# A change to a kernel

A Trainium2 kernel in raw Bass. Each change is traced through the code before it is run; then its result is given, and at the end why.

## The inputs

From the reference program:

~~~python
kernel_name = 'mk_adj_preln_d4_adj_256_8a90e8'
~~~

The reference program's inputs, by name, type and shape:

~~~text
x: float32 [2708, 256]
adj: float32 [2708, 2708]
L0_gnn_W: float32 [256, 256]
L0_gnn_a: float32 [512, 1]
L0_gnn_w_ih: float32 [768, 256]
L0_gnn_w_hh: float32 [768, 256]
L0_gnn_b_ih: float32 [768]
L0_gnn_b_hh: float32 [768]
L1_gnn_W: float32 [256, 256]
L2_gnn_W1: float32 [64, 256]
L2_gnn_W2: float32 [64, 64]
L2_gnn_W3: float32 [64, 256]
L2_gnn_U1: float32 [2, 256, 256]
L2_gnn_U2: float32 [2, 256, 256]
L2_gnn_ln_g: float32 [256]
L2_gnn_ln_b: float32 [256]
L3_gnn_W1: float32 [256, 32]
L3_gnn_W2: float32 [32, 256, 256]
L3_gnn_b: float32 [32, 256]
~~~

## The kernel

This version passes the check below. Parts that the changes do not touch are left out, as marked.

~~~python
import concourse.bass as bass
from concourse import mybir
from contextlib import ExitStack
F32 = mybir.dt.float32
F16 = mybir.dt.float16
BF16 = mybir.dt.bfloat16
F8 = mybir.dt.float8e4
I32 = mybir.dt.int32
ALU = mybir.AluOpType
ACT = mybir.ActivationFunctionType
AX = mybir.AxisListType
N, D = 2708, 256
T = -(-N // 128)
# ... lines 14 to 35 left out
def pipelined(eng, stages, count=T):
    deepest = max(lag for lag, _ in stages)
    first = deepest + deepest % 2 + 2
    pairs = (count - first) // 2
    def step(s):
        for lag, f in stages:
            if 0 <= s - lag < count:
                f(s - lag, (s - lag) % 2)
    for s in range(first):
        step(s)
    with eng.Fori(0, pairs, 1) as i:
        for u in range(2):
            for lag, f in stages:
                f(i * 2 + (first + u - lag), (first + u - lag) % 2)
    for s in range(first + 2 * pairs, count + deepest):
        step(s)
class Chain:
    def __init__(self, eng, sem, base=0):
        self.eng, self.sem, self.base, self.n = eng, sem, base, 0
    def __call__(self, instruction):
        self.n += 1
        instruction.then_inc(self.sem, 1)
        self.eng.wait_ge(self.sem, self.base + self.n)
class Steps:
    def __init__(self, eng, sem):
        self.eng, self.sem, self.n = eng, sem, 0
    def __call__(self, instruction):
        self.n += 1
        instruction.then_inc(self.sem, 1)
        return self.n
    def after(self, k=None):
        self.eng.wait_ge(self.sem, k or self.n)
def reuse(eng, sem, t, per=1, buffers=2):
    if not (isinstance(t, int) and t < buffers):
        eng.wait_ge(sem, t * per + (1 - buffers) * per)
def moved(eng, sem, t, k):
    eng.wait_ge(sem[k], t * 8 + (16 - 8 * k))
def reuse_moved(eng, sem, t, k):
    if not (isinstance(t, int) and t < 2):
        eng.wait_ge(sem[k], t * 8 - 8 * k)
def cols(a, t, width=D, off=0, n=None):
    return a[:, bass.ds(t * width + off, n or width)]
def hi(a, t, off=0, n=D):
    return cols(a, t, 2 * D, off, n)
def lo(a, t, off=0, n=D):
    return cols(a, t, 2 * D, D + off, n)
class Core:
    def __init__(self, nc, ctx):
        self.nc = nc
        sb = self.sb = lambda name, shape, dt=F32, c=ctx: c.enter_context(nc.sbuf_tensor(name, shape, dt))
        self.X = sb("X", [128, T * D])
        self.H = sb("H", [128, T * D])
        self.HL = sb("HL", [128, T * 2 * D], F16)
        self.idf = sb("idf", [128, 128])
        self.idh = sb("idh", [128, 128], F16)
        self.onesh = sb("onesh", [128, 1], F16)
        self.deg = sb("deg", [128, T])
        self.dinv = sb("dinv", [128, T])
        self.rdeg1 = sb("rdeg1", [128, T])
        self.bank = [ctx.enter_context(nc.psum_tensor(f"bank{b}", [128, BANK], F32)) for b in range(8)]
        self.fences = {e: ctx.enter_context(nc.semaphore(n)) for n, e in
                       (("act_fence", nc.scalar), ("pe_fence", nc.tensor), ("dve_fence", nc.vector),
                        ("pool_fence", nc.gpsimd))}
    def fence(self, eng):
        eng.sem_inc(self.fences[eng], 1)
def constants(core, x):
    nc = core.nc
    with nc.cleanup_on_exit(), ExitStack() as ctx:
        x_loaded = nc.alloc_semaphore("x_loaded")
        zeroed = nc.alloc_semaphore("zeroed")
        block = ctx.enter_context(nc.Block())
        @block.sync
        def _(sp):
            sp.dma_start(core.X[:].rearrange("p (t f) -> p t f", t=T),
                         x.rearrange("(t p) f -> p t f", p=128)).then_inc(x_loaded, 16)
            sp.wait_ge(x_loaded, 16)
        @block.gpsimd
        def _(pool):
            pool.memset(core.idf[:], 0.0).then_inc(zeroed, 1)
            pool.memset(core.idh[:], 0.0).then_inc(zeroed, 1)
            pool.memset(core.onesh[:], 1.0)
            pool.wait_ge(zeroed, 2)
            for m in (core.idf, core.idh):
                pool.affine_select(out=m[:], in_=m[:], compare_op=ALU.not_equal, fill=1.0, base=0,
                                   pattern=[[-1, 128]], channel_multiplier=1)
def rsqrt_vector(dve, root_ready, chain, v, r, root, a, b):
    dve.wait_ge(root_ready, 1)
    c = Chain(dve, chain)
    c(dve.reciprocal(a[:], root[:]))
    c(dve.tensor_tensor(b[:], a[:], a[:], ALU.mult))
    c(dve.tensor_tensor(b[:], b[:], v[:], ALU.mult))
    c(dve.tensor_scalar(b[:], b[:], -0.5, 1.5, ALU.mult, ALU.add))
    c(dve.tensor_tensor(r[:], a[:], b[:], ALU.mult))
def layernorm(core, name, src, relu=True, parts=False, scale_rows=None, affine=None, x_kept=None):
    nc, X, H, HL = core.nc, core.X, core.H, core.HL
    with nc.cleanup_on_exit(), ExitStack() as ctx:
        sem = {k: nc.alloc_semaphore(f"{name}_{k}")
# ... lines 133 to 139 stand in the diff
        if affine:
            gb = [sb(n, [128, D]) for n in ("g", "b")]
        block = ctx.enter_context(nc.Block())
        if affine:
            @block.sync
            def _(sp):
                for a, dram in zip(gb, affine):
                    sp.dma_start(a[:], dram.partition_broadcast(128)).then_inc(sem["affine_loaded"], 16)
                sp.dma_start(X[:].rearrange("p (t f) -> p t f", t=T),
                             x_kept.rearrange("(t p) f -> p t f", p=128)).then_inc(sem["affine_loaded"], 16)
# ... lines 150 to 164 stand in the diff
            dve.scalar_tensor_tensor(out=nmr[:], in0=m[:, 0, :], scalar=-1.0, in1=rstd[:],
                                     op0=ALU.mult, op1=ALU.mult).then_inc(sem["scales_ready"], 1)
            def split(t, k):
                reuse(dve, sem["lo_done"], t)
                dve.wait_ge(sem["rows_done"], t + 1)
                if scale_rows is None:
                    dve.tensor_scalar(u[k][:], cols(H, t), SH, None, ALU.mult).then_inc(sem["scaled"], 1)
                else:
                    dve.tensor_scalar(u[k][:], cols(H, t), cols(scale_rows, t, 1), SH,
                                      ALU.mult, ALU.mult).then_inc(sem["scaled"], 1)
            def low(t, k):
                dve.wait_ge(sem["hi_done"], t + 1)
                dve.tensor_tensor(lo(HL, t), u[k][:], hi(HL, t), ALU.subtract).then_inc(sem["lo_done"], 1)
            def scale_and_add(t, k):
                dve.wait_ge(sem["rows_done"], t + 1)
                c = Chain(dve, sem["affine_steps"], t * 2)
                c(dve.tensor_tensor(cols(H, t), cols(H, t), gb[0][:], ALU.mult))
                c(dve.tensor_tensor(cols(H, t), cols(H, t), gb[1][:], ALU.add))
                dve.tensor_tensor(cols(X, t), cols(X, t), cols(H, t), ALU.add)
            if affine:
                dve.wait_ge(sem["affine_loaded"], 48)
                pipelined(dve, [(0, scale_and_add)])
            if parts:
                pipelined(dve, [(0, split), (1, low)])
        @block.scalar
        def _(act):
            act.wait_ge(sem["var_ready"], 1)
            act.activation(root[:], ve[:], ACT.Sqrt).then_inc(sem["root_ready"], 1)
            act.wait_ge(sem["scales_ready"], 1)
            def rows(t, k):
                act.activation(cols(H, t), cols(src, t), ACT.Relu if relu else ACT.Identity,
                               bias=cols(nmr, t, 1), scale=cols(rstd, t, 1)).then_inc(sem["rows_done"], 1)
            def high(t, k):
                act.wait_ge(sem["scaled"], t + 1)
                core.fence(act)
                act.activation(hi(HL, t), u[k][:], ACT.Copy).then_inc(sem["hi_done"], 1)
            pipelined(act, [(0, rows), (1, high)] if parts else [(0, rows)])
def load_weight(sp, sem, dst, dram, rows=128):
    sp.dma_start(dst[:].rearrange("p (c n) -> p c n", n=dram.shape[1]),
                 dram.rearrange("(c p) n -> p c n", p=rows)).then_inc(sem, 16)
def transpose_parts(pe, ps, HL, t, idh):
    for c in range(2):
        pe.matmul(ps[:, c * 128:c * 128 + 128], hi(HL, t, c * 128, 128), idh[:], start=True, stop=False)
        last = pe.matmul(ps[:, c * 128:c * 128 + 128], lo(HL, t, c * 128, 128), idh[:],
                         start=False, stop=True)
    return last
def times_weight(pe, ps, xT, w, n=D, off=0, width=None, start=True, stop=True):
    width = width or n
    for c in range(2):
        last = pe.matmul(ps, xT[:, c * 128:c * 128 + 128], w[:, c * width + off:c * width + off + n],
                         start=start and c == 0, stop=stop and c == 1)
    return last
def attention_features(core, HLw, S, dB, dpB, dmin, W, a):
    nc, HL, idh = core.nc, core.HL, core.idh
    xt_bank, wh_bank = core.bank[0:2], core.bank[2:4]
    with nc.cleanup_on_exit(), ExitStack() as ctx:
        sem = lambda n: nc.alloc_semaphore(f"wh_{n}")
        loaded, xt_ready, xT_ready, wh_ready, hi_done, scores, scored, rep_ready, dB_done, tail, stored = (
            sem(n) for n in ("loaded", "xt_ready", "xT_ready", "wh_ready", "hi_done", "scores", "scored",
                             "rep_ready", "dB_done", "tail", "dB_ready"))
        sb = lambda n, s, d=F32: core.sb(f"wh_{n}", s, d, ctx)
        Wsb, aB = sb("W", [128, 2 * D]), sb("a", [128, 2 * D])
        xT = [sb(f"xT{k}", [128, D]) for k in range(2)]
        scr, sd = sb("scr", [128, 2 * D]), sb("sd", [128, 4])
        dcol, rep = sb("dcol", [128, T]), sb("rep", [128, NP])
        block = ctx.enter_context(nc.Block())
        @block.sync
        def _(sp):
            load_weight(sp, loaded, Wsb, W)
            sp.dma_start(aB[:], a.partition_broadcast(128)).then_inc(loaded, 16)
            sp.wait_ge(loaded, 32)
        @block.tensor
        def _(pe):
            pe.wait_ge(loaded, 32)
            def transposes(t, k):
                reuse(pe, xT_ready, t)
                transpose_parts(pe, xt_bank[k], HL, t, idh).then_inc(xt_ready, 1)
            def product(t, k):
                reuse(pe, scores, t, 2)
                pe.wait_ge(xT_ready, t + 1)
                times_weight(pe, wh_bank[k][:, 0:D], xT[k], Wsb).then_inc(wh_ready, 1)
            pipelined(pe, [(0, transposes), (1, product)])
# ... lines 247 to 255 left out
        def _(act):
# ... lines 257 to 260 left out
            def high(t, k):
                act.wait_ge(wh_ready, t + 1)
                core.fence(act)
                act.activation(hi(HLw, t), wh_bank[k][:, 0:D], ACT.Copy, scale=SH).then_inc(hi_done, 1)
            pipelined(act, [(0, evacuate), (1, high)])
# ... lines 266 to 270 left out
        def _(dve):
            dve.wait_ge(loaded, 32)
            def rest(t, k):
# ... lines 274 to 283 left out
                dve.tensor_copy(S[:, bass.ds(t, 1)], sd[:, 2 * k:2 * k + 1]).then_inc(scored, 1)
                dve.tensor_copy(dcol[:, bass.ds(t, 1)], sd[:, 2 * k + 1:2 * k + 2]).then_inc(scored, 1)
            pipelined(dve, [(0, rest)])
# ... lines 287 to 333 left out
def gat_gru(core, HLw, S, dpB, dmin, adj, adjT8, w_ih, w_hh, b_ih, b_hh):
    nc, X, H = core.nc, core.X, core.H
    p_bank, (a_bank, pv_bank, xt_bank, rz_bank, n_bank) = core.bank[0:3], core.bank[3:8]
    with nc.cleanup_on_exit(), ExitStack() as ctx:
        sem = lambda n: nc.alloc_semaphore(f"gat_{n}")
        sb = lambda n, s, d=F32: core.sb(f"gat_{n}", s, d, ctx)
        loaded, bias_sum, padded = sem("loaded"), sem("bias_sum"), sem("padded")
        adj_loaded, a8_stored = ([sem(f"{n}{k}") for k in range(2)] for n in ("adj_loaded", "a8_stored"))
        masked, small, exp_done, merged, p_ready, rs_ready = (
            sem(n) for n in ("masked", "small", "exp_done", "merged", "p_ready", "rs_ready"))
        pT_ready, hi_done, lo_done = sem("pT_ready"), sem("hi_done"), sem("lo_done")
        aT_ready, a8_done = sem("aT_ready"), sem("a8_done")
        pv_ready, hp_ready, xt_ready, xT_ready, gates_ready, gates_read = (
            sem(n) for n in ("pv_ready", "hp_ready", "xt_ready", "xT_ready", "gates_ready", "gates_read"))
        rz_done, reset_h, pre_n, n_done, gru_steps, updated = (
            sem(n) for n in ("rz_done", "reset_h", "pre_n", "n_done", "gru_steps", "updated"))
        wih, whh = sb("wih", [128, 6 * D]), sb("whh", [128, 6 * D])
        bi, bh = sb("bi", [128, 3 * D]), sb("bh", [128, 3 * D])
        A = [sb(f"A{k}", [128, NP]) for k in range(2)]
        P = [sb(f"P{k}", [128, NP]) for k in range(2)]
        E2 = sb("E2", [128, N])
        PhT = [core.HL[:, k * NP:(k + 1) * NP] for k in range(2)]
        PlT = [core.HL[:, (2 + k) * NP:(3 + k) * NP] for k in range(2)]
        a8 = [sb(f"a8{k}", [128, NP], F8) for k in range(2)]
        sm = sb("sm", [128, 16])
        rs = sb("rs", [128, 2])
        hp = [sb(f"hp{k}", [128, D]) for k in range(2)]
        hc = [sb(f"hc{k}", [128, D]) for k in range(2)]
        xT = [sb(f"xT{k}", [128, 2 * D]) for k in range(2)]
        rz = [sb(f"rz{k}", [128, 2 * D]) for k in range(2)]
        hn = [sb(f"hn{k}", [128, D]) for k in range(2)]
        inn = [sb(f"in{k}", [128, D]) for k in range(2)]
        sk = lambda k, j: sm[:, 8 * k + j:8 * k + j + 1]
        block = ctx.enter_context(nc.Block())
        @block.sync
        def _(sp):
            load_weight(sp, loaded, wih, w_ih)
            load_weight(sp, loaded, whh, w_hh)
            sp.dma_start(bi[:], b_ih.partition_broadcast(128)).then_inc(loaded, 16)
            sp.dma_start(bh[:], b_hh.partition_broadcast(128)).then_inc(loaded, 16)
            def load(t, k):
                reuse(sp, p_ready, t)
                reuse(sp, aT_ready, t, NCH)
                sp.dma_start(A[k][:], adj[bass.ds(t * 128, 128), :]).then_inc(adj_loaded[k], 16)
            def store(t, k):
                sp.wait_ge(a8_done, t * NCH + NCH)
                sp.dma_start(adjT8[bass.ds(t * 128, 128), :], a8[k][:].bitcast(F16)).then_inc(a8_stored[k], 16)
            pipelined(sp, [(0, load), (2, store)])
            for t in (T - 2, T - 1):
                moved(sp, a8_stored, t, t % 2)
        @block.gpsimd
        def _(pool):
            for k in range(2):
                pool.memset(P[k][:, N:NP], 0.0).then_inc(padded, 1)
        @block.vector
        def _(dve):
            dve.wait_ge(loaded, 64)
            dve.tensor_tensor(bi[:, 0:2 * D], bi[:, 0:2 * D], bh[:, 0:2 * D], ALU.add).then_inc(bias_sum, 1)
            dve.wait_ge(bias_sum, 1)
            def mask(t, k):
                reuse(dve, pT_ready, t, NCH)
                moved(dve, adj_loaded, t, k)
                c = Chain(dve, small, t * 7)
                core.fence(dve)
                c(dve.tensor_copy(sk(k, 0), S[:, bass.ds(t, 1)]))
                core.fence(dve)
                c(dve.tensor_tensor_reduce(out=P[k][:, 0:N], in0=A[k][:, 0:N], in1=dpB[:, 0:N], scale=1.0,
                                           scalar=0.0, op0=ALU.mult, op1=ALU.max, accum_out=sk(k, 1)))
                c(dve.tensor_tensor(sk(k, 2), sk(k, 0), dmin[:, 0:1], ALU.add))
                c(dve.tensor_tensor(sk(k, 3), sk(k, 2), sk(k, 1), ALU.add))
                c(dve.scalar_tensor_tensor(out=sk(k, 4), in0=sk(k, 3), scalar=SLOPE, in1=sk(k, 3),
                                           op0=ALU.mult, op1=ALU.max))
                c(dve.tensor_tensor(sk(k, 5), sk(k, 2), sk(k, 4), ALU.subtract))
                c(dve.scalar_tensor_tensor(out=sk(k, 6), in0=sk(k, 2), scalar=SLOPE, in1=sk(k, 4),
                                           op0=ALU.mult, op1=ALU.subtract))
            def probabilities(t, k):
                dve.wait_ge(exp_done, t * 2 + 2)
                dve.tensor_tensor(P[k][:, 0:N], P[k][:, 0:N], E2[:], ALU.max).then_inc(merged, 1)
                dve.wait_ge(merged, t + 1)
                dve.scalar_tensor_tensor(out=P[k][:, 0:N], in0=P[k][:, 0:N], scalar=1.0, in1=A[k][:, 0:N],
                                         op0=ALU.mult, op1=ALU.mult, accum_out=sk(k, 7)).then_inc(p_ready, 1)
            def lows(t, k):
# ... lines 416 to 428 stand in the diff
                dve.tensor_tensor(rz[k][:], rz_bank[:], bi[:, 0:2 * D], ALU.add).then_inc(gates_read, 1)
                dve.tensor_tensor(inn[k][:], n_bank[:, 0:D], bi[:, 2 * D:], ALU.add).then_inc(gates_read, 1)
                dve.tensor_tensor(hn[k][:], n_bank[:, D:], bh[:, 2 * D:], ALU.add).then_inc(gates_read, 1)
            def candidate(t, k):
                dve.wait_ge(rz_done, t + 1)
                dve.scalar_tensor_tensor(out=hn[k][:], in0=rz[k][:, 0:D], scalar=1.0, in1=hn[k][:],
                                         op0=ALU.add, op1=ALU.mult).then_inc(reset_h, 1)
                dve.wait_ge(reset_h, t + 1)
                dve.scalar_tensor_tensor(out=inn[k][:], in0=hn[k][:], scalar=0.5, in1=inn[k][:],
                                         op0=ALU.mult, op1=ALU.add).then_inc(pre_n, 1)
            def update(t, k):
                dve.wait_ge(n_done, t + 1)
                c = Chain(dve, gru_steps, t * 3)
                c(dve.tensor_tensor(hn[k][:], cols(H, t), inn[k][:], ALU.subtract))
                c(dve.scalar_tensor_tensor(out=hn[k][:], in0=rz[k][:, D:], scalar=1.0, in1=hn[k][:],
                                           op0=ALU.add, op1=ALU.mult))
# ... lines 445 to 452 stand in the diff
                reuse(act, merged, t, buffers=1)
                act.wait_ge(small, t * 7 + 7)
                act.activation(E2[:], P[k][:, 0:N], ACT.Exp, bias=sk(k, 6), scale=SLOPE).then_inc(exp_done, 1)
                act.activation(P[k][:, 0:N], P[k][:, 0:N], ACT.Exp, bias=sk(k, 5)).then_inc(exp_done, 1)
            def transposed(t, k):
                def adjacency(n, b, m):
                    act.wait_ge(aT_ready, t * NCH + n + 1)
                    core.fence(act)
                    act.activation(a8[k][:, b * 128:(b + m) * 128], a_bank[:, 0:m * 128], ACT.Copy,
                                   saturate=False).then_inc(a8_done, 1)
                reuse(act, pv_ready, t)
                reuse_moved(act, a8_stored, t, k)
                high_parts(act, p_bank, PhT[k], pT_ready, hi_done, t, adjacency)
            def features(t, k):
                reuse(act, gates_ready, t)
                act.wait_ge(xt_ready, t + 1)
                act.activation(xT[k][:], xt_bank[:], ACT.Copy).then_inc(xT_ready, 1)
            def sigmoids(t, k):
                act.wait_ge(gates_read, t * 3 + 3)
                act.activation(rz[k][:], rz[k][:], ACT.Tanh, scale=0.5).then_inc(rz_done, 1)
# ... lines 473 to 479 stand in the diff
            pe.wait_ge(loaded, 64)
            def transposes(t, k):
                def adjacency(n, b, m):
                    if not (isinstance(t, int) and t * NCH + n < 1):
                        pe.wait_ge(a8_done, t * NCH + n)
                    for j in range(m):
                        last = pe.transpose(a_bank[:, j * 128:j * 128 + 128],
                                            A[k][:, (b + j) * 128:(b + j) * 128 + 128], core.idf[:])
                    last.then_inc(aT_ready, 1)
                pe.wait_ge(p_ready, t + 1)
                transpose_rows(pe, p_bank, P[k], core.idf, lo_done, pT_ready, t, adjacency)
            def product(t, k):
                reuse(pe, hp_ready, t, 3, buffers=1)
                pe.wait_ge(lo_done, t * NCH + NCH)
                pe.wait_ge(a8_done, t * NCH + NCH)
                core.fence(pe)
                probabilities_times(pe, pv_bank[:, 0:D], PhT[k], PlT[k], HLw)
                for j in range(T):
                    last = pe.matmul(pv_bank[:, D:D + 1], a8[k][:, j * 128:j * 128 + 128], core.onesh[:],
                                     start=j == 0, stop=j == T - 1)
                last.then_inc(pv_ready, 1)
            def features(t, k):
                reuse(pe, xT_ready, t, buffers=1)
                pe.wait_ge(hp_ready, t * 3 + 3)
                for j, a in enumerate((hp[k], hp[k], hc[k], hc[k])):
                    last = pe.transpose(xt_bank[:, j * 128:j * 128 + 128],
                                        a[:, j % 2 * 128:j % 2 * 128 + 128], core.idf[:])
                last.then_inc(xt_ready, 1)
            def gates(t, k):
                reuse(pe, gates_read, t, 3, buffers=1)
                pe.wait_ge(xT_ready, t + 1)
                x_hp, x_h = xT[k][:, 0:D], xT[k][:, D:]
                times_weight(pe, rz_bank[:], x_hp, wih, 2 * D, 0, 3 * D, stop=False)
                times_weight(pe, rz_bank[:], x_h, whh, 2 * D, 0, 3 * D, start=False)
                times_weight(pe, n_bank[:, 0:D], x_hp, wih, D, 2 * D, 3 * D)
                times_weight(pe, n_bank[:, D:], x_h, whh, D, 2 * D, 3 * D).then_inc(gates_ready, 1)
            pipelined(pe, [(1, transposes), (3, features), (2, product), (3, gates)])
def degrees(core):
    nc, deg = core.nc, core.deg
    with nc.cleanup_on_exit(), ExitStack() as ctx:
        root_ready, newton, step = (nc.alloc_semaphore(f"deg_{n}") for n in ("root", "newton", "step"))
        root, a, b = (core.sb(f"deg_{n}_sb", [128, T], F32, ctx) for n in ("root", "a", "b"))
        block = ctx.enter_context(nc.Block())
        @block.scalar
        def _(act):
            act.activation(root[:], deg[:], ACT.Sqrt).then_inc(root_ready, 1)
        @block.vector
        def _(dve):
            c = Chain(dve, step)
            c(dve.tensor_scalar(a[:], deg[:], 1.0, None, ALU.add))
            c(dve.reciprocal(core.rdeg1[:], a[:]))
            rsqrt_vector(dve, root_ready, newton, deg, core.dinv, root, a, b)
def gcn(core, adjT8, W):
    nc, X, HL = core.nc, core.X, core.HL
    y_bank, t_bank, o_bank = core.bank[0:2], core.bank[2:4], core.bank[4:6]
    with nc.cleanup_on_exit(), ExitStack() as ctx:
        sem = lambda n: nc.alloc_semaphore(f"gcn_{n}")
        sb = lambda n, s, d=F32: core.sb(f"gcn_{n}", s, d, ctx)
        a8_loaded = [sem(f"a8_loaded{k}") for k in range(2)]
        loaded, y_ready, y_done, yt_ready, yT_ready, o_ready, added = (
            sem(n) for n in ("loaded", "y_ready", "y_done", "yt_ready", "yT_ready", "o_ready", "added"))
        Wsb = sb("W", [128, 2 * D])
        a8 = [sb(f"a8{k}", [128, NP], F8) for k in range(2)]
        y, yT = [sb(f"y{k}", [128, D]) for k in range(2)], [sb(f"yT{k}", [128, D]) for k in range(2)]
        block = ctx.enter_context(nc.Block())
        @block.sync
        def _(sp):
            load_weight(sp, loaded, Wsb, W)
            def load(t, k):
                reuse(sp, y_ready, t)
                sp.dma_start(a8[k][:].bitcast(F16), adjT8[bass.ds(t * 128, 128), :]).then_inc(a8_loaded[k], 16)
            pipelined(sp, [(0, load)])
        @block.tensor
        def _(pe):
            pe.wait_ge(loaded, 16)
            def product(t, k):
                reuse(pe, y_done, t)
                moved(pe, a8_loaded, t, k)
                core.fence(pe)
                adjacency_times(pe, y_bank[k][:, 0:D], a8[k], HL).then_inc(y_ready, 1)
# ... lines 560 to 570 left out
            pipelined(pe, [(0, product), (1, transposes), (2, weight)])
        @block.scalar
        def _(act):
# ... lines 574 to 577 left out
            pipelined(act, [(1, evacuate)])
        @block.vector
        def _(dve):
            def scale(t, k):
                reuse(dve, yt_ready, t)
                dve.wait_ge(y_ready, t + 1)
                dve.tensor_scalar(y[k][:], y_bank[k][:, 0:D], cols(core.dinv, t, 1), None,
                                  ALU.mult).then_inc(y_done, 1)
            def add(t, k):
                dve.wait_ge(o_ready, t + 1)
                dve.tensor_tensor(cols(X, t), cols(X, t), o_bank[k][:, 0:D], ALU.add).then_inc(added, 1)
            pipelined(dve, [(0, scale), (2, add)])
def keys(core, name, src, kT, W3, x_kept=None):
    nc = core.nc
    t_bank, k_bank = core.bank[0:2], core.bank[2:4]
    with nc.cleanup_on_exit(), ExitStack() as ctx:
        sem = lambda n: nc.alloc_semaphore(f"{name}_{n}")
# ... lines 595 to 607 left out
        def _(pe):
            pe.wait_ge(loaded, 16)
            def transposes(t, k):
                reuse(pe, xT_ready, t)
                transpose_parts(pe, t_bank[k], src, t, core.idh).then_inc(xt_ready, 1)
# ... lines 613 to 619 left out
            pipelined(pe, [(0, transposes), (1, product)])
        @block.scalar
        def _(act):
# ... lines 623 to 626 left out
            pipelined(act, [(0, evacuate)])
        @block.vector
        def _(dve):
            def keep(t, k):
                dve.wait_ge(k_ready, t + 1)
                dve.tensor_scalar(kT[:, bass.ds(t * 128, 128)], k_bank[k][0:DA, 0:128], 1.0, None,
                                  ALU.mult).then_inc(k_done, 1)
            pipelined(dve, [(0, keep)])
def diffusion_step(core, name, srcA, srcF, dstA, dstF, kT, adjT8, W1, W2, U1, U2):
# ... lines 636 to 638 left out
    with nc.cleanup_on_exit(), ExitStack() as ctx:
        sem = lambda n: nc.alloc_semaphore(f"{name}_{n}")
        sb = lambda n, s, d=F32: core.sb(f"{name}_{n}", s, d, ctx)
# ... lines 642 to 645 left out
        search, verified, extra, exact, flag, p_ready = (
            sem(n) for n in ("search", "verified", "extra", "exact", "flag", "p_ready"))
# ... lines 648 to 681 left out
        def _(sp):
# ... lines 683 to 686 left out
            def load(p, q):
                for j in range(2):
                    t = p * 2 + j
                    reuse(sp, pv_ready, t)
                    sp.dma_start(a8[j][:].bitcast(F16),
                                 adjT8[bass.ds(t * 128, 128), :]).then_inc(a8_loaded[j], 16)
            pipelined(sp, [(1, load)], T // 2)
        @block.gpsimd
        def _(pool):
# ... lines 696 to 699 left out
            def guess(p, q):
# ... lines 701 to 703 left out
                core.fence(pool)
# ... lines 705 to 724 left out
                core.fence(pool)
            pipelined(pool, [(0, guess)], T // 2)
        @block.tensor
        def _(pe):
            pe.wait_ge(loaded, 64)
            pe.wait_ge(padded, 3)
            def multiply(p, q):
                for j in range(2):
                    t = p * 2 + j
                    pe.wait_ge(p_ready, t + 1)
# ... lines 735 to 738 left out
                    core.fence(pe)
# ... lines 740 to 752 left out
            def logits(p, q):
                for j in range(2):
# ... lines 755 to 763 left out
                    core.fence(pe)
# ... lines 765 to 771 left out
            pipelined(pe, [(0, logits), (2, multiply)], T // 2)
        @block.scalar
        def _(act):
# ... lines 775 to 777 left out
            def products(t):
                act.wait_ge(taken, t * 2 + 2)
                if dstA is not None:
                    core.fence(act)
# ... lines 782 to 792 left out
            def logits(p, q):
                reuse(act, p_ready, p, 2)
# ... lines 795 to 826 left out
            pipelined(act, [(0, logits), (2, multiply_first), (0, exponentials), (2, multiply_between),
                            (0, guess), (2, multiply_last)], T // 2)
        @block.vector
        def _(dve):
            def lows(t, j):
                low_parts(dve, p_bank, PhT, PlT, hi_done, lo_done, t)
            def take(t, j):
# ... lines 834 to 839 left out
                dve.tensor_scalar(vf[:], f_bank[:, 0:D], cols(core.rdeg1, t, 1), None,
# ... lines 841 to 846 left out
            def update(t, j):
                dve.wait_ge(u_ready, t + 1)
                dve.tensor_tensor(cols(H, t), cols(H, t), pv_bank[:, D:], ALU.add).then_inc(u_added, 1)
# ... lines 850 to 868 left out
            def search_round(s, q, n, top):
# ... lines 870 to 892 left out
                if n:
                    s(dve.reciprocal(recip[:], diff[:, 2:4]))
# ... lines 895 to 1003 left out
            def top_p(p, q, others):
                dve.wait_ge(exp_done, p * 4 + 4)
                core.fence(dve)
# ... lines 1007 to 1029 left out
                core.fence(dve)
# ... lines 1031 to 1055 left out
                dve.reciprocal(rk[:, 0:2], need[:]).then_inc(p_ready, 2)
                dve.wait_ge(p_ready, p * 2 + 2)
# ... lines 1058 to 1060 left out
            def step(p, q, search=True, last=True, first=True, leftover=True):
                def others(n):
                    before = (p - 1) * 2
                    if n == 1 and leftover:
                        update(before - 1, 1)
                    if n == 3 and last:
                        lows(before, 0)
# ... lines 1068 to 1071 left out
                    if n == 5 and last:
                        update(before, 0)
                        lows(before + 1, 1)
# ... lines 1075 to 1081 left out
            def largest(p, q):
                for j in range(2):
                    t = p * 2 + j
                    dve.wait_ge(l_done, t * NL + NL)
                    core.fence(dve)
# ... lines 1087 to 1097 left out
            update(2 * G - 1, 1)
def filters(core, X3, W1, W2, b):
# ... lines 1100 to 1102 left out
    with nc.cleanup_on_exit(), ExitStack() as ctx:
        sem = lambda n: nc.alloc_semaphore(f"fil_{n}")
        sb = lambda n, s, d=F32: core.sb(f"fil_{n}", s, d, ctx)
# ... lines 1106 to 1134 left out
        def _(dve):
# ... lines 1136 to 1141 left out
            def lows(t, k):
# ... lines 1143 to 1162 left out
            def bias(t, k):
                dve.wait_ge(nb_ready, t + 1)
                dve.tensor_scalar(cols(H, t), n_bank[k][:, D:], 1.0, None, ALU.mult).then_inc(nb_done, 1)
            pipelined(dve, [(2, bias), (2, weigh), (3, low), (0, lows)])
        @block.scalar
        def _(act):
# ... lines 1169 to 1171 left out
            def features(t, k):
# ... lines 1173 to 1181 left out
            def high(t, k):
                act.wait_ge(scaled, t + 1)
                core.fence(act)
                act.activation(hi(X3, t), acc[k][:], ACT.Copy).then_inc(x_hi, 1)
            pipelined(act, [(0, features), (1, nodes), (2, high)])
        @block.tensor
        def _(pe):
# ... lines 1189 to 1216 left out
            pipelined(pe, [(0, transposes), (1, nodes), (2, bias), (2, products)])
def gather(core, X3, adjT8, out):
    nc, X, H = core.nc, core.X, core.H
    with nc.cleanup_on_exit(), ExitStack() as ctx:
        sem = lambda n: nc.alloc_semaphore(f"out_{n}")
# ... lines 1222 to 1227 left out
        def _(sp):
            def load(t, k):
                reuse(sp, ready, t)
                sp.dma_start(a8[k][:].bitcast(F16), adjT8[bass.ds(t * 128, 128), :]).then_inc(a8_loaded[k], 16)
            def store(t, k):
                sp.wait_ge(finished, t + 1)
                sp.dma_start(out[bass.ds(t * 128, 128), :], y[k][:]).then_inc(stored[k], 16)
            pipelined(sp, [(0, load), (2, store)])
# ... lines 1236 to 1238 left out
        def _(pe):
            def product(t, k):
                reuse(pe, summed, t)
                moved(pe, a8_loaded, t, k)
                core.fence(pe)
                adjacency_times(pe, core.bank[k][:, 0:D], a8[k], X3).then_inc(ready, 1)
            pipelined(pe, [(0, product)])
        @block.vector
        def _(dve):
            def add(t, k):
                reuse_moved(dve, stored, t, k)
                dve.wait_ge(ready, t + 1)
                dve.scalar_tensor_tensor(out=y[k][:], in0=core.bank[k][:, 0:D], scalar=1 / SX,
                                         in1=cols(H, t), op0=ALU.mult, op1=ALU.add).then_inc(summed, 1)
                dve.wait_ge(summed, t + 1)
                dve.scalar_tensor_tensor(out=y[k][:], in0=y[k][:], scalar=0.0, in1=cols(X, t),
                                         op0=ALU.max, op1=ALU.add).then_inc(finished, 1)
            pipelined(dve, [(0, add)])
# ... lines 1257 to 1259 left out
        core = Core(nc, whole)
# ... lines 1261 to 1265 left out
            S, dmin, dpB = (core.sb(n, [128, m], F32, ctx) for n, m in (("S", T), ("dmin", 1), ("dpB", NP)))
# ... lines 1267 to 1325 left out
~~~

## The check

Each version is built for the chip and then run in the instruction-level simulator with its race detector on. The run must end, and the outputs must be finite and agree with the reference within bounds. A version can fail by a data race, a semaphore race, a deadlock, NaN or inf, wrong values, a read of memory that it has not written, or a refusal by the build. The simulator fills memory that was never written with NaN and refuses most reads of bytes that still belong to an earlier tile. The race detector takes semaphore waits and drains, with what follows from them, as order. Queue order serves between TensorE's matmuls and transposes, except in the row-tile case below; on another engine it does not order a compute instruction's write after an earlier compute instruction's read, whatever the distance. It also counts as data races, when nothing orders them, two engines on one PSUM bank and 32-partition quadrant, reads included; two matmuls from different row tiles of one tiling mode into one bank and quadrant; and two Pool instructions in which different Q7 cores both read or both write the same 16 partitions, the cores being counted from each operand's start partition. A wait on an engine's compute instruction covers its earlier compute instructions. Most reads of SBUF or PSUM bytes last written under another tensor's name are refused, padding included.

## Change 1, to the kernel above

~~~diff
--- before.py
+++ after.py
@@ -133,7 +133,7 @@
                for k in ("stats_done", "aggregated", "var_ready", "root_ready", "newton", "scales_ready",
                          "rows_done", "scaled", "hi_done", "lo_done", "affine_loaded", "affine_steps")}
         sb = lambda n, s, d=F32: core.sb(f"{name}_{n}", s, d, ctx)
-        stats, mv2 = sb("stats", [128, 2, 6]), sb("mv2", [128, 2, 2])
+        stats = sb("stats", [128, T * 6])
         mv = sb("mv", [128, T * 2])
         ve, rstd, nmr, root, ta, tb = (sb(n, [128, T]) for n in ("ve", "rstd", "nmr", "root", "ta", "tb"))
         u = [sb(f"u{k}", [128, D]) for k in range(2)]
@@ -150,15 +150,12 @@
         @block.vector
         def _(dve):
             def statistics(t, k):
-                dve.bn_stats(stats[:, k, :], cols(src, t)).then_inc(sem["stats_done"], 1)
-                dve.wait_ge(sem["stats_done"], t + 1)
-                core.fence(dve)
-                dve.bn_aggr(mv2[:, k, :], stats[:, k, :]).then_inc(sem["aggregated"], 1)
-                dve.wait_ge(sem["aggregated"], t * 2 + 1)
-                dve.tensor_scalar(mv[:, bass.ds(t * 2, 2)], mv2[:, k, :], 1.0, None,
-                                  ALU.mult).then_inc(sem["aggregated"], 1)
+                dve.bn_stats(cols(stats, t, 6), cols(src, t)).then_inc(sem["stats_done"], 1)
             pipelined(dve, [(0, statistics)])
-            dve.wait_ge(sem["aggregated"], 2 * T)
+            dve.wait_ge(sem["stats_done"], T)
+            for t in range(T):
+                dve.bn_aggr(mv[:, 2 * t:2 * t + 2], stats[:, 6 * t:6 * t + 6]).then_inc(sem["aggregated"], 1)
+            dve.wait_ge(sem["aggregated"], T)
             m = mv[:].rearrange("p (t s) -> p s t", s=2)
             dve.tensor_scalar(ve[:], m[:, 1, :], EPS, None, ALU.add).then_inc(sem["var_ready"], 1)
             rsqrt_vector(dve, sem["root_ready"], sem["newton"], ve, rstd, root, ta, tb)
@@ -416,13 +413,14 @@
                 low_parts(dve, p_bank, PhT[k], PlT[k], hi_done, lo_done, t)
             def take_product(t, k):
                 reuse(dve, xt_ready, t)
-                dve.reciprocal(rs[:, k:k + 1], sk(k, 7)).then_inc(rs_ready, 1)
                 dve.wait_ge(rs_ready, t + 1)
                 dve.tensor_copy(hc[k][:], cols(H, t)).then_inc(hp_ready, 1)
                 dve.wait_ge(pv_ready, t + 1)
                 dve.tensor_scalar(hp[k][:], pv_bank[:, 0:D], rs[:, k:k + 1], 1 / (SP * SH),
                                   ALU.mult, ALU.mult).then_inc(hp_ready, 1)
                 dve.tensor_copy(core.deg[:, bass.ds(t, 1)], pv_bank[:, D:D + 1]).then_inc(hp_ready, 1)
+            def row_scale(t, k):
+                dve.reciprocal(rs[:, k:k + 1], sk(k, 7)).then_inc(rs_ready, 1)
             def gates(t, k):
                 reuse(dve, updated, t)
                 dve.wait_ge(gates_ready, t + 1)
@@ -445,8 +443,8 @@
                 c(dve.scalar_tensor_tensor(out=hn[k][:], in0=hn[k][:], scalar=0.5, in1=inn[k][:],
                                            op0=ALU.mult, op1=ALU.add))
                 dve.tensor_tensor(cols(X, t), cols(X, t), hn[k][:], ALU.add).then_inc(updated, 1)
-            pipelined(dve, [(0, mask), (1, lows), (2, take_product), (0, probabilities),
-                            (5, update), (4, candidate), (3, gates)])
+            pipelined(dve, [(3, take_product), (0, mask), (1, row_scale), (6, update), (4, gates), (1, lows),
+                            (5, candidate), (0, probabilities)])
         @block.scalar
         def _(act):
             def exps(t, k):
@@ -473,7 +471,7 @@
             def tanh(t, k):
                 act.wait_ge(pre_n, t + 1)
                 act.activation(inn[k][:], inn[k][:], ACT.Tanh).then_inc(n_done, 1)
-            pipelined(act, [(0, exps), (1, transposed), (3, features), (4, tanh), (3, sigmoids)])
+            pipelined(act, [(1, transposed), (3, features), (0, exps), (4, sigmoids), (5, tanh)])
         @block.tensor
         def _(pe):
             pe.wait_ge(padded, 2)
~~~

### Trace

1. The hunks, in diff order.
 - Hunk 1: `stats` becomes [128, T*6] and `mv2` goes.
 - Hunk 2: `statistics` keeps only `bn_stats`, one 6-column slot per tile. An unrolled run of `bn_aggr` writes `mv`, and the final `aggregated` wait drops from 2T to T.
 - Hunk 3: in `gat_gru`, the reciprocal that writes `rs[:, k]` from `sk(k, 7)` moves out of `take_product` into a new `row_scale`.
 - Hunk 4: the DVE stage list becomes take_product 3, mask 0, row_scale 1, update 6, gates 4, lows 1, candidate 5, probabilities 0.
 - Hunk 5: the ACT stage list becomes transposed 1, features 3, exps 0, sigmoids 4, tanh 5.

2. Sizes. N = 2708 gives T = 22. `stats` holds 132 fp32 = 528 bytes per partition, where 48 + 16 bytes stood. The growth is under half a KiB.

3. Does the layernorm still order its statistics? Tile 0 writes columns 0-5, tile 10 writes 60-65, tile 21 writes 126-131. All are disjoint, so no wait is needed between them. `dve.wait_ge(sem["stats_done"], T)` asks for 22, the sum of all 22 increments. Each `bn_aggr` then reads 6 finished columns and writes `mv[:, 2t:2t+2]`, mean then variance, as `m[:, 0, :]` and `m[:, 1, :]` expect. The 22 `aggregated` increments meet the wait for T before `ve` reads `mv`. ACT starts `rows` only after `scales_ready`, so in-place writes to `src` come after all the reads. Each statistics wait asks for the full total, so it needs every increment. This part holds.

4. Loop geometry in `gat_gru`. On DVE, deepest = 6, so first = 8, pairs = 7, and the loop covers steps 8 to 21. The tail is steps 22 to 27. Step s runs take_product(s-3), mask(s), row_scale(s-1), update(s-6), gates(s-4), lows(s-1), candidate(s-5), probabilities(s). ACT has deepest = 5 and first = 8 as well, with tail steps 22 to 26.

5. Can the new orders deadlock? Take step 12.
 - DVE take_product(9) needs `pv_ready` 10, from PE product(9) in PE step 11. That sits behind PE transposes(10), which needs lows(10) of DVE step 11, and features(8), which needs take_product(8) of DVE step 11. All are earlier on DVE.
 - mask(12) needs the pT chunks of tile 10, from PE step 11.
 - update(6) needs tanh(6) of ACT step 11, fed by candidate(6) of DVE step 11.
 - gates(8) needs PE gates(8) of step 11. That needs ACT features(8) of step 11 and `gates_read` of tile 7, from DVE step 11.
 - lows(11) needs ACT transposed(11), first in ACT step 12, and PE transposes(11). Apart from the `lo_done` of earlier chunks of lows(11) itself, both follow only work fed by DVE step 11, p_ready 12 included.
 - candidate(7) needs sigmoids(7) of ACT step 11.
 - probabilities(12) needs exps(12). Ahead of it on ACT stands features(9), which needs PE features(9), itself needing take_product(9), already issued in this step.
 Every edge points backwards, so no cycle appears.

6. Slots of the other buffers.
 - PlT: lows(11) overwrites slot 1, last read by product(9). The `pv_ready` 10 wait in take_product(9) opens the same step.
 - rz, inn, hn: gates(8) reuses slot 0 of tile 6 and waits `updated` >= 7. update(6) runs just before it and supplies that.
 - hc and hp: `reuse(dve, xt_ready, t)` waits for features(t-2).
 - `pv_bank`: product(t) on PE waits for 3t `hp_ready` increments, which cover the reads of tile t-1.

7. The moved read: what orders `sk(k, 7)` before `row_scale`? It is written by probabilities(s-1) as `accum_out`, at the end of step s-1, and `row_scale` has no wait of its own. At step 12, mask(12) stands between. Its `Chain` increments `small` and waits on each of its 7 instructions, and such a wait covers the earlier DVE instructions, probabilities(11) among them. So the read is ordered in steps 1 to 21.

8. The written slot: who reads `rs[:, k]` before it is overwritten? take_product(s-3) reads `rs[:, (s-3)%2]` and row_scale(s-1) writes the same column. At step 12 both use column 1. The `tensor_scalar` of take_product(9) is again covered by the `small` waits of mask(12). So both hazards rest on mask running between the two stages.

9. Step 22, the first of the tail. `pipelined` tests `0 <= s - lag < count`: mask(22) fails it and is not emitted. take_product(19), then row_scale(21), are emitted back to back:
 - `dve.wait_ge(pv_ready, 20)`
 - `tensor_scalar(hp[1], ..., rs[:, 1:2], ...)` then_inc `hp_ready`
 - `tensor_copy(core.deg[:, 19], ...)` then_inc `hp_ready`
 - `reciprocal(rs[:, 1:2], sk(1, 7))` then_inc `rs_ready`
 DVE executes no wait between the `tensor_scalar` that reads `rs[:, 1:2]` and the reciprocal that writes it. The check says queue order off TensorE does not order a write after an earlier read, whatever the distance. Nothing else connects the two, so this pair is unordered.

10. Is the read of `sk(1, 7)` also loose at step 22? probabilities(21) raised `p_ready` to 22. The waits after it are `xt_ready` >= 18, `rs_ready` >= 20 and `pv_ready` >= 20. PE product(19) follows transposes(20), which waited only for `p_ready` 21, and row_scale(19) is older still. None covers probabilities(21). The Trainium skill's VectorE page says DRAIN does not make a same-engine read-after-write safe, though it reports that an intervening op removed the staleness in measurement. take_product's ops intervene here, so this pair is weaker evidence than step 9.

11. Could the pair in step 9 be saved by `rs_ready` itself? `dve.wait_ge(rs_ready, 20)` comes before the `tensor_scalar`, so it cannot report that the read has ended. `hp_ready` is waited on by PE, and no DVE wait on a PE result that follows it stands before the reciprocal. The first such waits come with update(16) and later stages, after the reciprocal. Nothing closes it.

12. Weighing. The layernorm rewrite holds, no cycle was found, and values would probably come out right in an in-order execution. The write-after-read on `rs[:, 1:2]` in step 22 is unordered on every schedule, because the unrolled tail lacks the mask whose waits separated the stages. The read of `sk(1, 7)` is a second suspect in the same place. The forecast is that the detector reports a data race there.

Verdict before the run: it fails with a data race (chance of passing: 6 in 100).

### Result

The version failed with a data race.

~~~text
RaceCondition: Single-core race (core 0)
READ(gat_sm) without proper synchronization with prior op WRITE(gat_sm) which is DVE instruction #786, but this READ is only synchronized with DVE instructions through #785.
Prior Instruction I-1452 : DVE TensorScalarPtr wait:S[gat_merged]>=R[DVE_tmp_1449] out=[dt.float32@gat_P1_set:[[2816, 128], [1, 2708]], dt.float32@gat_sm_set+15:[[16, 128], [1, 1]]] in=[dt.float32@gat_P1_set:[[2816, 128], [1, 2708]], 1, dt.float32@gat_A1_set:[[2816, 128], [1, 2708]]] op0=AluOpType.mult reverse0=False op1=AluOpType.mult reverse1=False apply_transpose=False is_tensor_scalar_addr=False is_scalar_tensor_tensor=True is_tensor_tensor_scan=False negate_second_output=False  update:S[gat_p_ready]++1
Current Instruction I-1461 : DVE Reciprocal out=[dt.float32@gat_rs_set+1:[[2, 128], [1, 1]]] in=[dt.float32@gat_sm_set+15:[[16, 128], [1, 1]]]  update:S[gat_rs_ready]++1
~~~

## Trying a fix

Step 10 found it: the READ is `row_scale(21)` on `sk(1, 7)`, `gat_sm_set+15`; the WRITE, #786, is `probabilities(21)`, while waits reach only #785. `row_scale` needs its own `p_ready` wait, and an `hp_ready` wait for the `rs[:, 1:2]` pair of step 9.

~~~diff
--- before.py
+++ after.py
@@ -421,4 +421,6 @@
                 dve.tensor_copy(core.deg[:, bass.ds(t, 1)], pv_bank[:, D:D + 1]).then_inc(hp_ready, 1)
             def row_scale(t, k):
+                reuse(dve, hp_ready, t, 3)
+                dve.wait_ge(p_ready, t + 1)
                 dve.reciprocal(rs[:, k:k + 1], sk(k, 7)).then_inc(rs_ready, 1)
             def gates(t, k):
~~~

`p_ready` >= t + 1 covers `probabilities(t)`, and `reuse` asks `hp_ready` for 3t - 3, all three increments of `take_product(t - 2)`. At t = 21 that is 22 and 60. Both come from instructions earlier on DVE, in the prologue, loop and tail alike, so neither wait can deadlock, and later increments follow the waits. The remaining risk is another missing order in the tail that the first message hid; the printed stages show none. Chance of passing: 90 in 100.

The patched version passed the check.

The pass confirms that both added waits can be met and that the reported read is now ordered; the patched version was not run on a chip. The patch cures the fault and keeps the change. By the check's rule the `hp_ready` wait alone would cover both pairs at t = 21, because take_product(19) is issued after probabilities(21). Up to `row_scale(20)` the `small` waits of the mask in the same step already cover what the two added waits ask, so only `row_scale(21)` gains new order. The passing run tested both waits together.

## Why change 1 failed

The check's rule decides the case: a DVE read needs a wait or an explicit drain that covers the earlier DVE write. Before the change, the reciprocal stood in `take_product`, two steps after `probabilities`, behind later stages' waits.

On a chip, take_product's operations stand between write and read, and the VectorE page measured that one intervening operation removes the staleness. It is likely that only the checker objects; not run.

The trace in hindsight. The forecast of a data race in step 22 was right. Steps 7, 9 and 10 decided it. Step 10's "this pair is weaker evidence than step 9" is false for this check: the message names exactly that read. The overwrite that steps 9 and 12 put first is not named by the message, yet no printed wait ordered it; the patched version orders it, since `hp_ready` >= 21*3 - 3 = 60 counts all three increments of take_product(19). Step 11 is wrong about the first later waits: update(16) waits for no PE result that follows take_product(19), and what covers the read there is its own `gru_steps` wait. The passing result supports, in the simulator, step 5's finding of no deadlock and step 3's account of the statistics.

To carry over. When a stage is moved between software-pipelined stages that carry its only covering waits, check each prologue and tail step in which a stage that carries such a wait is not emitted, here the first tail step, where the lag-0 stage is gone, for both the value it reads and the slot it overwrites.
